# A change to a kernel

A Trainium2 kernel in Tile for eight cores. Each change is traced through the code before it is run; then its result is given, and at the end why.

## The inputs

From the reference program:

~~~python
kernel_name = 'mk_hybrid_d1_jaxref_r8_4687b9'
~~~

The reference program's inputs, by name, type and shape, before any split over the cores:

~~~text
L0_attn_a_inputs: bfloat16 [2, 1024, 512]
L0_attn_a_conv_w: bfloat16 [3, 512, 384]
L0_attn_a_conv_b: bfloat16 [384]
L0_attn_a_wq: bfloat16 [128, 16, 64]
L0_attn_a_bq: bfloat16 [16, 64]
L0_attn_a_wk: bfloat16 [128, 16, 64]
L0_attn_a_bk: bfloat16 [16, 64]
L0_attn_a_wv: bfloat16 [128, 16, 64]
L0_attn_a_bv: bfloat16 [16, 64]
L0_attn_a_wo: bfloat16 [16, 64, 128]
L0_attn_a_bo: bfloat16 [128]
L0_attn_a_proj_w: bfloat16 [128, 512]
L0_attn_a_proj_b: bfloat16 [512]
L0_attn_b_weight_qkv: bfloat16 [6144, 512]
L0_attn_b_weight_proj: bfloat16 [512, 4096]
L0_ffn_gate_w: bfloat16 [16, 512]
L0_ffn_u: bfloat16 [896, 512]
L0_ffn_g: bfloat16 [896, 512]
L0_ffn_d: bfloat16 [512, 896]
~~~

## The kernel

This version passes the check below.

~~~python
import heapq
import numpy as np
import concourse.bass as bass
import concourse.tile as tile
from concourse import mybir
from concourse.libnrt import PhysicalAddress, get_dma_mask_from_physical, logical_to_physical_core_id
from concourse.masks import make_identity
BF = mybir.dt.bfloat16
H = mybir.dt.float16
F32 = mybir.dt.float32
U32 = mybir.dt.uint32
ALU = mybir.AluOpType
AF = mybir.ActivationFunctionType
AX = mybir.AxisListType
ET = mybir.EngineType
GROUPS = [list(range(8))]
EPS = 1e-5
NEG = -1e9
def input_shard_spec():
    return {}
DVE, ACT, POOL = "DVE", "ACT", "POOL"
class Event:
    def __init__(self):
        self.t = None
class Schedule:
    def __init__(self):
        self.t, self.live, self.seq = 0.0, 0, 0
        self.free = {DVE: 0.0, ACT: 0.0, POOL: 0.0}
        self.todo = {DVE: [], ACT: [], POOL: []}
        self.heap = []
        self.fill = None
    def push(self, at, fn):
        self.seq += 1
        heapq.heappush(self.heap, (at, self.seq, fn))
    def chain(self, delay, ops, ev=None, free=0, gap=190.0, urgent=0):
        ops = list(ops)
        def run(i, at):
            eng, ns, fn = ops[i][:3]
            fn()
            self.free[eng] = at + ns
            self.push(at + ns, lambda: self.dispatch(eng, at + ns))
            done = at + (ops[i][3] if len(ops[i]) > 3 else ns)
            if i + 1 < len(ops):
                self.push(done + 130.0, lambda: ready(i + 1, done + 130.0))
                return
            if ev is not None:
                ev.t = done + 180.0
            if free:
                self.push(done, lambda: self.release(free))
        def ready(i, at):
            eng = ops[i][0]
            self.seq += 1
            heapq.heappush(self.todo[eng], (-urgent, self.seq, lambda t: run(i, t)))
            if self.free[eng] <= at:
                self.dispatch(eng, at)
        at = self.t + delay + gap
        self.push(at, lambda: ready(0, at))
    def dispatch(self, eng, at):
        if self.todo[eng] and self.free[eng] <= at:
            heapq.heappop(self.todo[eng])[2](at)
    def release(self, k):
        self.live -= k
    def advance(self):
        while self.heap and self.heap[0][0] <= self.t:
            heapq.heappop(self.heap)[2]()
    def run(self, streams):
        st = [dict(g=g, ready=self.t, wait=None) for g in streams]
        while st or self.heap:
            self.advance()
            if not st and not self.heap:
                break
            for s in st:
                if s["wait"] is not None and s["wait"].t is not None:
                    s["ready"] = max(s["ready"], s["wait"].t)
                    s["wait"] = None
            live = [s for s in st if s["wait"] is None]
            now = [s for s in live if s["ready"] <= self.t]
            if not now or self.live > 6:
                times = [s["ready"] for s in live if s["ready"] > self.t] + [h[0] for h in self.heap[:1]]
                assert times, f"streams wait for each other: {self.t} {self.live} {[s['g'].__name__ for s in st]}"
                t = max(self.t, min(times))
                if self.fill is not None and st and self.live <= 6 and t - self.t > 250.0:
                    self.fill(min(512, int((t - self.t) * 1.6)))
                self.t = t
                continue
            s = now[0]
            try:
                y = next(s["g"])
            except StopIteration:
                st.remove(s)
                continue
            if isinstance(y, Event):
                s["wait"] = y
            elif isinstance(y, tuple):
                s["ready"] = max(self.t, y[1])
            else:
                self.t += y
                s["ready"] = self.t
def cols(n):
    return n / 1.95
def kernel(tc, ins, outs):
    nc = tc.nc
    x_in = ins["L0_attn_a_inputs"]
    out = outs[0]
    edge = np.ones((8, 4, 1), np.float32)
    edge[0, 0:2] = 0.0
    edge[7, 2:4] = 0.0
    edge_t = nc.inline_tensor(edge, name="edge_mask")
    with (
        tc.sbuf_pool(name="wts", bufs=1) as wp_,
        tc.sbuf_pool(name="act", bufs=1) as ap_,
        tc.sbuf_pool(name="rot", bufs=2) as rp,
        tc.sbuf_pool(name="rot1", bufs=1) as r1,
        tc.psum_pool(name="ps", bufs=8) as pp,
        tc.sbuf_pool(name="sh", bufs=1) as sh,
    ):
        class Region:
            def __init__(self, at=0):
                self.at = at
            def tile(self, shape, dt, name):
                t = sh.tile(shape, dt, name=name, offset=self.at)
                n = int(np.prod(shape[1:])) * mybir.dt.size(dt)
                self.at += (n + 31) // 32 * 32
                return t
        aa, ab = Region(), Region()
        S = Schedule()
        chain = S.chain
        def bank(dt=F32, n=512):
            S.live += 1
            return pp.tile([128, n], dt, name="bank", tag="bank")
        cw = aa.tile([128, 12, 384], BF, name="cw")
        cwv = ins["L0_attn_a_conv_w"][:, :, :].rearrange("k (c p) f -> p (k c) f", p=128)
        def load_cw(eng, k):
            eng.dma_start(out=cw[:, 4 * k : 4 * k + 4, :], in_=cwv[:, 4 * k : 4 * k + 4, :])
        load_cw(nc.scalar, 1)
        pid = nc.sync.partition_id()
        xb = wp_.tile([128, 2, 512], BF, name="xb")
        for n in (1, 0):
            nc.sync.dma_start(out=xb[:, n, :], in_=x_in[n, bass.ds(pid * 128, 128), :])
        xh = wp_.tile([4, 512], BF, name="xh")
        lft = (pid * 128 + 1023) % 1024
        rgt = (pid * 128 + 128) % 1024
        nc.sync.dma_start(out=xh[0:2, :], in_=x_in[:, bass.ds(lft, 1), :].rearrange("n p f -> (n p) f"))
        nc.sync.dma_start(out=xh[2:4, :], in_=x_in[:, bass.ds(rgt, 1), :].rearrange("n p f -> (n p) f"))
        msk = wp_.tile([4, 1], F32, name="msk")
        nc.sync.dma_start(out=msk[:], in_=edge_t[bass.ds(pid, 1), :, :].rearrange("a p f -> (a p) f"))
        load_cw(nc.sync, 0)
        load_cw(nc.sync, 2)
        bst = wp_.tile([20, 128], BF, name="bst")
        nc.scalar.dma_start(out=bst[0:3, :], in_=ins["L0_attn_a_conv_b"][:].rearrange("(c p) -> c p", p=128))
        for i, nm in enumerate(("bq", "bv")):
            nc.scalar.dma_start(
                out=bst[3 + 8 * i : 11 + 8 * i, :],
                in_=ins["L0_attn_a_" + nm][:, :].rearrange("(c a) e -> c (a e)", a=2),
            )
        nc.scalar.dma_start(out=bst[19:20, :], in_=ins["L0_attn_a_bo"][:].unsqueeze(0))
        wqkv_a = []
        for nm in ("wq", "wk", "wv"):
            t = aa.tile([128, 1024], BF, name=nm)
            nc.sync.dma_start(out=t[:], in_=ins["L0_attn_a_" + nm][:, :, :].rearrange("d h e -> d (h e)"))
            wqkv_a.append(t)
        wq, wk, wv = wqkv_a
        wo = aa.tile([128, 8, 128], BF, name="wo")
        nc.sync.dma_start(
            out=wo[:], in_=ins["L0_attn_a_wo"][:, :, :].rearrange("(c a) e d -> (a e) c d", a=2)
        )
        pw = wp_.tile([128, 512], BF, name="pw")
        nc.sync.dma_start(out=pw[:], in_=ins["L0_attn_a_proj_w"][:, :])
        pb = wp_.tile([128, 512], BF, name="pb")
        nc.sync.dma_start(out=pb[:], in_=ins["L0_attn_a_proj_b"][:].unsqueeze(0).to_broadcast([128, 512]))
        gate = wp_.tile([128, 4, 16], BF, name="gate")
        nc.sync.dma_start_transpose(gate[:], ins["L0_ffn_gate_w"][:, :])
        gw = wp_.tile([128, 4, 896], BF, name="gw")
        uw = wp_.tile([128, 4, 896], BF, name="uw")
        dw = wp_.tile([128, 7, 512], BF, name="dw")
        nc.sync.dma_start_transpose(gw[:], ins["L0_ffn_g"][:, :])
        nc.sync.dma_start_transpose(uw[:], ins["L0_ffn_u"][:, :])
        nc.sync.dma_start_transpose(dw[:], ins["L0_ffn_d"][:, :])
        qkvT, wpT = [], []
        for g in range(8):
            t = wp_.tile([128, 4, 768], BF, name=f"qkvT{g}")
            nc.sync.dma_start_transpose(t[:], ins["L0_attn_b_weight_qkv"][g * 768 : (g + 1) * 768, :])
            qkvT.append(t)
        for g in range(8):
            t = wp_.tile([128, 4, 512], BF, name=f"wpT{g}")
            nc.sync.dma_start_transpose(t[:], ins["L0_attn_b_weight_proj"][:, g * 512 : (g + 1) * 512])
            wpT.append(t)
        ones = wp_.tile([128, 512], BF, name="ones")
        nc.vector.memset(ones[:], 1.0)
        mhalf = wp_.tile([128, 4], F32, name="mhalf")
        nc.vector.memset(mhalf[:], -0.5)
        mv0 = wp_.tile([128, 3, 2], F32, name="mv0")
        nc.vector.memset(mv0[:], 1.0)
        ident = wp_.tile([128, 128], BF, name="ident")
        make_identity(nc, ident[:])
        idh = wp_.tile([128, 128], H, name="idh")
        nc.gpsimd.tensor_copy(idh[:], ident[:])
        cm = wp_.tile([128, 128], BF, name="cm")
        nc.gpsimd.memset(cm[:], 0.0)
        nc.gpsimd.affine_select(cm[:], cm[:], pattern=[[-1, 128]], base=0, channel_multiplier=1,
                                compare_op=ALU.is_ge, fill=NEG)
        cmT = wp_.tile([128, 128], BF, name="cmT")
        nc.gpsimd.memset(cmT[:], 0.0)
        nc.gpsimd.affine_select(cmT[:], cmT[:], pattern=[[1, 128]], base=0, channel_multiplier=-1,
                                compare_op=ALU.is_ge, fill=NEG)
        mpad = [aa.tile([128, 128], H, name=f"mpad{i}") for i in range(4)]
        for i in range(4):
            nc.gpsimd.memset(mpad[i][:], 0.0)
        vaug = aa.tile([128, 2, 16, 65], H, name="vaug")
        nc.gpsimd.memset(vaug[:, :, :, 64:65], 1.0)
        warm = wp_.tile([128, 1], F32, name="warm")
        nc.scalar.activation(warm[:], mhalf[:, 0:1], AF.Exp)
        xnT = aa.tile([128, 4, 2, 130], H, name="xnT")
        xhn = aa.tile([4, 512], H, name="xhn")
        kT = [aa.tile([128, 8, 128], H, name=f"kT{n}") for n in range(2)]
        qT = [aa.tile([128, 8, 128], H, name=f"qT{n}") for n in range(2)]
        xc = [aa.tile([128, 3, 128], H, name=f"xc{n}") for n in range(2)]
        xres = [aa.tile([128, 512], F32, name=f"xres{n}") for n in range(2)]
        osb = [aa.tile([128, 1024], H, name=f"osb{n}") for n in range(2)]
        oT = [aa.tile([128, 8, 128], H, name=f"oT{n}") for n in range(2)]
        over = Region()
        pT = [(over if i < 2 else aa).tile([128, 8, 128], H, name=f"pT{i}") for i in range(4)]
        mT = [aa.tile([128, 128], H, name=f"mT{i}") for i in range(4)]
        wpad = [ap_.tile([128, 128], H, name=f"wpad{n}") for n in range(2)]
        exq = wp_.tile([128, 896], BF, name="exq")
        x1 = [ap_.tile([128, 512], F32, name=f"x1_{n}") for n in range(2)]
        x2 = [ap_.tile([128, 512], F32, name=f"x2_{n}") for n in range(2)]
        x3 = [ap_.tile([128, 512], F32, name=f"x3_{n}") for n in range(2)]
        mine = [ap_.tile([128, 512], BF, name=f"mine{n}") for n in range(2)]
        bT = wp_.tile([128, 20], F32, name="bT")
        bTb = wp_.tile([128, 8], H, name="bTb")
        b8 = wp_.tile([128, 11], F32, name="b8")
        bo2 = wp_.tile([128, 1], F32, name="bo2")
        yT = ab.tile([128, 4, 2, 128], H, name="yT")
        xd = ab.tile([128, 4, 128], H, name="xd")
        v0 = ab.tile([128, 8, 128], H, name="v0")
        v1 = ab.tile([128, 8, 128], H, name="v1")
        kd = ab.tile([128, 8, 128], H, name="kd")
        vs = ab.tile([128, 8, 128], H, name="vs")
        vd = ab.tile([128, 8, 128], H, name="vd")
        wps = ab.tile([128, 8, 512], H, name="wps")
        tv = ab.tile([128, 32, 128], H, name="tv")
        every = [ab.tile([128, 8, 512], BF, name=f"every{n}") for n in range(2)]
        qs = [ab.tile([128, 4, 128], H, name=f"qs{i}") for i in range(4)]
        def events(k):
            return [Event() for _ in range(k)]
        def ln_ops(n, xt, xn, mask=None, P=128):
            st = rp.tile([128, 6], F32, name="st")
            mv = rp.tile([128, 2], F32, name="mv")
            ve = rp.tile([128, 1], F32, name="ve")
            rs = rp.tile([128, 1], F32, name="rs")
            def scale():
                if mask is not None:
                    nc.vector.tensor_mul(rs[:P], rs[:P], mask)
                nc.vector.tensor_scalar(xn, xt, mv[:P, 0:1], rs[:P], ALU.subtract, ALU.mult)
            return [
                (DVE, 602, lambda: nc.vector.bn_stats(st[:P], xt)),
                (DVE, 75, lambda: nc.vector.bn_aggr(mv[:P], st[:P])),
                (DVE, 70, lambda: nc.vector.tensor_scalar_add(ve[:P], mv[:P, 1:2], EPS)),
                (POOL, 505, lambda: nc.gpsimd.tensor_tensor(rs[:P], ve[:P], mhalf[:P, 0:1], op=ALU.pow)),
                (DVE, 456, scale),
            ]
        def xn_tile(n):
            return rp.tile([128, 512], H, name=f"xn{n}")
        def s_T(xn, dst, ev_in, ev_out):
            yield ev_in
            pt = bank(H, 1024)
            for h in range(4):
                nc.tensor.transpose(pt[:, h * 128 : (h + 1) * 128], xn[:, h * 128 : (h + 1) * 128], idh[:])
            chain(cols(512), [(ACT, 478, lambda: nc.scalar.copy(dst, pt[:, 0:512].rearrange("p (c t) -> p c t", c=4)))],
                  ev_out, 1)
            yield cols(512)
        order = tc.manual_schedule(engines={ET.PE, ET.DVE, ET.Activation, ET.Pool})
        order.__enter__()
        pwarm = bank()
        for i in range(10):
            nc.tensor.matmul(pwarm[:], ones[:, 0:128], ones[:], start=True, stop=True)
        S.live = 0
        S.t = 3400.0
        def keep_clock(n):
            p = pp.tile([128, 512], F32, name="bank", tag="bank")
            nc.tensor.matmul(p[:, 0:n], ones[:, 0:128], ones[:, 0:n], start=True, stop=True)
        S.fill = keep_clock
        ev_n0, ev_T0, ev_c = events(2), events(2), [events(3) for _ in range(2)]
        ev_nh, ev_h, ev_b = Event(), Event(), Event()
        xn0 = [xn_tile(n) for n in range(2)]
        chain(0.0, ln_ops(1, xb[:, 1, :], xn0[1][:]), ev_n0[1], gap=550.0, urgent=1)
        chain(0.0, ln_ops(0, xb[:, 0, :], xn0[0][:]), ev_n0[0], gap=1600.0)
        chain(0.0, ln_ops(2, xh[:], xhn[:], msk[:], 4), ev_nh, gap=2700.0)
        def gconst():
            for n in range(2):
                nc.gpsimd.memset(wpad[n][:], 0.0)
            nc.gpsimd.memset(exq[:], 1.0)
            nc.gpsimd.affine_select(exq[:], exq[:], pattern=[[1, 896]], base=0, channel_multiplier=-56,
                                    compare_op=ALU.is_ge, fill=0.0)
            nc.gpsimd.affine_select(exq[:], exq[:], pattern=[[-1, 896]], base=55, channel_multiplier=56,
                                    compare_op=ALU.is_ge, fill=0.0)
        ev_x = Event()
        chain(0.0, [(POOL, 2800, gconst)], gap=5000.0)
        chain(0.0, [(POOL, 1105, lambda: nc.gpsimd.tensor_add(xres[1][:], xb[:, 1, :], pb[:])),
                    (POOL, 1105, lambda: nc.gpsimd.tensor_add(xres[0][:], xb[:, 0, :], pb[:]))], gap=10500.0)
        def s_halo():
            yield ev_nh
            pth = bank(H, 1024)
            for h in range(4):
                nc.tensor.transpose(pth[:, h * 4 : h * 4 + 4], xhn[:, h * 128 : (h + 1) * 128], idh[0:4, 0:4])
            pthv = pth[:, 0:16].rearrange("p (c s n) -> p c s n", c=4, s=2)
            def put():
                nc.vector.tensor_copy(xnT[:, :, :, 0], pthv[:, :, 0, :])
                nc.vector.tensor_copy(xnT[:, :, :, 129], pthv[:, :, 1, :])
            chain(200.0, [(DVE, 150, put)], ev_h, 1)
            yield 200.0
        def s_bias():
            yield "at", 6800.0
            pbt = bank(BF, 1024)
            nc.tensor.transpose(pbt[:, 0:20], bst[:, :], ident[0:20, 0:20])
            def put():
                nc.vector.tensor_copy(bT[:], pbt[:, 0:20])
                nc.vector.tensor_copy(bTb[:], pbt[:, 11:19])
                nc.vector.tensor_scalar_mul(b8[:, 0:1], bT[:, 0:1], 0.125)
                nc.vector.tensor_scalar_mul(b8[:, 3:11], bT[:, 3:11], 0.125)
            chain(100.0, [(DVE, 300, put)], ev_b, 1)
            yield 100.0
        def s_bo():
            yield "at", 13500.0
            pbo = bank()
            for c in range(8):
                nc.tensor.matmul(pbo[:, 0:1], wo[:, c, :], bTb[:, c : c + 1], start=(c == 0), stop=(c == 7))
            chain(250.0, [(DVE, 70, lambda: nc.vector.tensor_add(bo2[:], pbo[:, 0:1], bT[:, 19:20]))], None, 1)
            yield 250.0
        def s_conv(n):
            yield ev_T0[n]
            if n == 0:
                yield ev_h
                yield ev_b
            pcs = [bank() for _ in range(3)]
            for k in (1, 0, 2):
                if k == 0:
                    yield ev_h
                    yield ev_b
                if k == 2:
                    yield "at", 8700.0
                for c in range(3):
                    for h in range(4):
                        nc.tensor.matmul(pcs[c][:, 0:128], cw[:, 4 * k + h, c * 128 : (c + 1) * 128],
                                         xnT[:, h, n, k : k + 128], start=(k == 1 and h == 0), stop=(k == 2 and h == 3))
                    if k == 2:
                        sc_, bias = (0.125, b8[:, 0:1]) if c == 0 else (1.0, bT[:, c : c + 1])
                        chain(cols(512), [(ACT, 250, lambda c=c, sc_=sc_, bias=bias: nc.scalar.activation(
                            xc[n][:, c, :], pcs[c][:, 0:128], AF.Identity, bias=bias, scale=sc_))], ev_c[n][c], 1)
                    yield cols(512)
        ev_q, ev_k = [events(2) for _ in range(2)], [events(2) for _ in range(2)]
        ev_v = [events(2) for _ in range(2)]
        def s_qkv(n):
            def v(hh):
                pv = bank()
                nc.tensor.matmul(pv[:], xc[n][:, 2, :], wv[:, hh * 512 : (hh + 1) * 512], start=True, stop=True)
                chain(cols(512), [(ACT, 478, lambda: nc.scalar.copy(
                    vaug[:, n, hh * 8 : hh * 8 + 8, 0:64], pv[:].rearrange("p (h e) -> p h e", e=64)))],
                    ev_v[n][hh], 1)
            for hf in range(2):
                cs = slice(4 * hf, 4 * hf + 4)
                yield ev_c[n][0]
                if n == 1 and hf == 0:
                    yield "at", 9800.0
                pq = bank()
                for j in range(4):
                    c = 4 * hf + j
                    nc.tensor.matmul(pq[:, j * 128 : (j + 1) * 128], wq[:, c * 128 : (c + 1) * 128], xc[n][:, 0, :],
                                     start=True, stop=True)
                chain(cols(512), [(DVE, 600, lambda pq=pq, cs=cs: nc.vector.tensor_tensor(
                    qT[n][:, cs, :], pq[:].rearrange("p (a t) -> p a t", a=4),
                    b8[:, 3 + cs.start : 3 + cs.stop].unsqueeze(2).to_broadcast([128, 4, 128]), op=ALU.add))],
                    ev_q[n][hf], 1)
                yield cols(512)
                yield ev_c[n][1]
                if n == 1 and hf == 0:
                    yield "at", 10600.0
                pk = bank()
                for j in range(4):
                    c = 4 * hf + j
                    nc.tensor.matmul(pk[:, j * 128 : (j + 1) * 128], wk[:, c * 128 : (c + 1) * 128], xc[n][:, 1, :],
                                     start=True, stop=True)
                chain(cols(512), [(ACT, 478, lambda pk=pk, cs=cs: nc.scalar.copy(
                    kT[n][:, cs, :], pk[:].rearrange("p (a t) -> p a t", a=4)))], ev_k[n][hf], 1)
                yield cols(512)
            for hh in range(2):
                yield ev_c[n][2]
                yield "at", 11500.0
                v(hh)
                yield cols(512)
        ev_m, ev_e = [events(2) for _ in range(2)], [events(2) for _ in range(2)]
        ev_p, ev_o = [[events(2) for _ in range(2)] for _ in range(2)], [events(2) for _ in range(2)]
        ev_s = [events(2) for _ in range(2)]
        LO, HI = slice(0, 64), slice(64, 128)
        def s_score(n):
            for hf in range(2):
                i = 2 * n + hf
                yield ev_q[n][hf]
                yield ev_k[n][hf]
                sb = [bank(), bank()]
                for s in sb:
                    nc.tensor.matmul(s[:].rearrange("p (a b) -> p a b", a=4), ident[:],
                                     cm[:].unsqueeze(1).to_broadcast([128, 4, 128]), start=True, stop=False)
                for j in range(4):
                    for s, r in zip(sb, (LO, HI)):
                        nc.tensor.matmul(s[:, j * 128 : (j + 1) * 128], qT[n][r, 4 * hf + j, :],
                                         kT[n][r, 4 * hf + j, :], start=False, stop=(j == 3))
                def mx(z, s=sb, i=i):
                    nc.vector.tensor_reduce(out=mpad[i][:, 64 * z : 64 * z + 4],
                                            in_=s[z][:].rearrange("p (a b) -> p a b", a=4),
                                            axis=AX.X, op=ALU.max, negate=True)
                pe = cols(1536) + 216.0
                chain(pe, [(DVE, 1200, lambda mx=mx: (mx(0), mx(1)))], ev_m[n][hf], 2)
                yield pe
        def s_max(n):
            for hf in range(2):
                i = 2 * n + hf
                yield ev_m[n][hf]
                pm = bank(H, 1024)
                nc.tensor.transpose(pm[:, 0:128], mpad[i][:], idh[:])
                chain(cols(128), [(DVE, 131, lambda i=i, pm=pm: nc.vector.tensor_copy(mT[i][:], pm[:, 0:128]))],
                      ev_e[n][hf], 1)
                yield cols(128)
        def s_exp(n):
            for hf in range(2):
                i = 2 * n + hf
                yield ev_e[n][hf]
                sb = [bank(), bank()]
                for s in sb:
                    nc.tensor.matmul(s[:].rearrange("p (a b) -> p a b", a=4), ident[:],
                                     cmT[:].unsqueeze(1).to_broadcast([128, 4, 128]), start=True, stop=False)
                for j in range(4):
                    for s, r, o in zip(sb, (LO, HI), (0, 64)):
                        nc.tensor.matmul(s[:, j * 128 : (j + 1) * 128],
                                         ident[r, o + j : o + j + 1].to_broadcast([64, 128]), mT[i][r, :],
                                         start=False, stop=False)
                for j in range(4):
                    for s, r in zip(sb, (LO, HI)):
                        nc.tensor.matmul(s[:, j * 128 : (j + 1) * 128], kT[n][r, 4 * hf + j, :],
                                         qT[n][r, 4 * hf + j, :], start=False, stop=(j == 3))
                pe = cols(2048) + 216.0
                for z, s in enumerate(sb):
                    chain(pe, [(ACT, 478, lambda i=i, z=z, s=s: nc.scalar.activation(
                        pT[i][:, 4 * z : 4 * z + 4, :], s[:].rearrange("p (a b) -> p a b", a=4), AF.Exp))],
                        ev_p[n][hf][z], 1)
                yield pe
        def s_pv(n):
            for hf in range(2):
                i = 2 * n + hf
                ob = osb[n][:].rearrange("p (b a z e) -> p b a z e", b=2, a=4, z=2)
                for z in range(2):
                    yield ev_p[n][hf][z]
                    yield ev_v[n][hf]
                    o = bank()
                    for j in range(4):
                        nc.tensor.matmul(o[:, j * 65 : j * 65 + 65], pT[i][:, 4 * z + j, :],
                                         vaug[:, n, 8 * hf + 2 * j + z, :], start=True, stop=True)
                    ov = o[:, 0:260].rearrange("p (a e) -> p a e", e=65)
                    rc = rp.tile([128, 4, 1], F32, name="rc")
                    chain(cols(260), [
                        (DVE, 90, lambda rc=rc, ov=ov: nc.vector.reciprocal(rc[:], ov[:, :, 64:65])),
                        (DVE, 335, lambda rc=rc, ov=ov, d=ob[:, hf, :, z, :]: nc.vector.tensor_tensor(
                            d, ov[:, :, 0:64], rc[:].to_broadcast([128, 4, 64]), op=ALU.mult)),
                    ], ev_o[n][hf] if z else None, 1)
                    yield cols(260)
        ev_x1 = events(2)
        xn1 = [xn_tile(n) for n in range(2)]
        def s_out(n):
            ev_oT, ev_o2 = events(2), Event()
            for hf in range(2):
                yield ev_o[n][hf]
                pt = bank(H, 1024)
                for c in range(4):
                    cc = 4 * hf + c
                    nc.tensor.transpose(pt[:, c * 128 : (c + 1) * 128], osb[n][:, cc * 128 : (cc + 1) * 128], idh[:])
                chain(cols(512), [(ACT, 478, lambda hf=hf, pt=pt: nc.scalar.copy(
                    oT[n][:, 4 * hf : 4 * hf + 4, :], pt[:, 0:512].rearrange("p (c t) -> p c t", c=4)))],
                    ev_oT[hf], 1)
                yield cols(512)
            po = None
            for hf in range(2):
                yield ev_oT[hf]
                po = po or bank()
                for c in range(4 * hf, 4 * hf + 4):
                    nc.tensor.matmul(po[:, 0:128], wo[:, c, :], oT[n][:, c, :], start=(c == 0), stop=(c == 7))
                if hf:
                    oT2 = rp.tile([128, 128], H, name="oT2")
                    chain(cols(512), [(DVE, 200, lambda: nc.vector.tensor_scalar_add(oT2[:], po[:, 0:128], bo2[:]))],
                          ev_o2, 1)
                yield cols(512)
            yield ev_o2
            py = bank()
            nc.tensor.matmul(py[:], oT2[:], pw[:], start=True, stop=True)
            chain(cols(512), [(DVE, 602, lambda: (nc.vector.tensor_add(x1[n][:], py[:], xres[n][:]), S.release(1)))]
                  + ln_ops(n, x1[n][:], xn1[n][:]), ev_x1[n], urgent=1)
            yield cols(512)
        CH = ((0, 4), (4, 7))
        class Ffn:
            def __init__(self, n, xn, ev_x):
                self.n, self.xn, self.ev_x = n, xn, ev_x
                self.ev_T, self.ev_h = Event(), events(2)
                self.ev_g, self.ev_g0 = Event(), Event()
            def head(self):
                n = self.n
                xT = self.xT = r1.tile([128, 4, 128], H, name="xT" + str(n))
                yield from s_T(self.xn, xT[:], self.ev_x, self.ev_T)
                yield self.ev_T
                pl = bank()
                for h in range(4):
                    nc.tensor.matmul(pl[:, 0:16], xT[:, h, :], gate[:, h, :], start=(h == 0), stop=(h == 3))
                m8 = rp.tile([128, 8], F32, name="m8")
                nb = rp.tile([128, 1], F32, name="nb")
                th = rp.tile([128, 16], F32, name="th")
                mk = rp.tile([128, 16], F32, name="mk")
                def bias():
                    nc.vector.tensor_scalar(nb[:], m8[:, 0:1], m8[:, 1:2], -0.5, ALU.add, ALU.mult)
                    nc.vector.tensor_scalar(mk[:], pl[:, 0:16], m8[:, 1:2], 0.5, ALU.is_ge, ALU.mult)
                chain(50.0, [
                    (DVE, 81, lambda: nc.vector.max(m8[:], pl[:, 0:16])),
                    (DVE, 270, bias, 130),
                    (ACT, 158, lambda: nc.scalar.activation(th[:], pl[:, 0:16], AF.Tanh, bias=nb[:])),
                    (DVE, 85, lambda: nc.vector.scalar_tensor_tensor(
                        out=wpad[n][:, 0:16], in0=th[:], scalar=1.0, in1=mk[:], op0=ALU.add, op1=ALU.mult)),
                ], self.ev_g, 1, urgent=1)
                self.ev_g0.t = S.t + 50.0
                yield 50.0
            def up(self):
                n = self.n
                yield self.ev_g0
                xT = self.xT
                hh = self.hh = r1.tile([128, 7, 128], H, name="hh" + str(n))
                ev_w = Event()
                def proj(p, wt, i):
                    lo, hi = CH[i]
                    for c in range(lo, hi):
                        o = slice((c - lo) * 128, (c - lo + 1) * 128)
                        for h in range(4):
                            nc.tensor.matmul(p[:, o], wt[:, h, c * 128 : (c + 1) * 128], xT[:, h, :],
                                             start=(h == 0), stop=(h == 3))
                W = [(hi - lo) * 128 for lo, hi in CH]
                sgs = []
                for i in range(2):
                    pg = bank()
                    proj(pg, gw, i)
                    sg = rp.tile([128, 512], H, name=f"sg{n}")
                    sgs.append(sg)
                    chain(cols(4 * W[i]), [(ACT, 110 + 0.72 * W[i], lambda i=i, pg=pg: nc.scalar.activation(
                        sgs[i][:, 0 : W[i]], pg[:, 0 : W[i]], AF.Silu))], None, 1)
                    yield cols(4 * W[i])
                hu = rp.tile([128, 512], H, name=f"sw{n}")
                sw = rp.tile([128, 512], H, name=f"sw{n}")
                wT = rp.tile([128, 128], H, name=f"wT{n}")
                yield self.ev_g
                pwT = bank(H, 1024)
                nc.tensor.transpose(pwT[:, 0:128], wpad[n][:], idh[:])
                chain(cols(128), [(ACT, 158, lambda: nc.scalar.copy(wT[:], pwT[:, 0:128]))], ev_w, 1, urgent=1)
                yield cols(128)
                pu0 = bank()
                proj(pu0, uw, 0)
                chain(cols(2048), [(DVE, 600, lambda: nc.vector.tensor_mul(hu[:], sgs[0][:], pu0[:]))], None, 1)
                yield cols(2048)
                yield ev_w
                def expand(i):
                    lo, hi = CH[i]
                    p = bank()
                    for c in range(lo, hi):
                        o = slice((c - lo) * 128, (c - lo + 1) * 128)
                        nc.tensor.matmul(p[:, o], exq[:, c * 128 : (c + 1) * 128], wT[:], start=True, stop=True)
                    return p
                def hid(i):
                    lo, hi = CH[i]
                    return hh[:, lo:hi, :].rearrange("p c t -> p (c t)")
                pe0 = expand(0)
                chain(cols(512), [(DVE, 600, lambda: nc.vector.tensor_mul(hid(0), hu[:], pe0[:]))], self.ev_h[0], 1)
                yield cols(512)
                pe1 = expand(1)
                chain(cols(384), [(DVE, 470, lambda: nc.vector.tensor_mul(sw[:, 0:384], sgs[1][:, 0:384],
                                                                         pe1[:, 0:384]))], None, 1)
                yield cols(384)
                pu1 = bank()
                proj(pu1, uw, 1)
                chain(cols(1536), [(DVE, 470, lambda: nc.vector.tensor_mul(hid(1), sw[:, 0:384], pu1[:, 0:384]))],
                      self.ev_h[1], 1)
                yield cols(1536)
            def down(self, xt, dst, parts=1, tail=(), ev=None):
                w = 512 // parts
                sl = [slice(f0, f0 + w) for f0 in range(0, 512, w)]
                pys = []
                for fs in sl:
                    yield self.ev_h[0]
                    py = bank()
                    pys.append(py)
                    for c in range(4):
                        nc.tensor.matmul(py[:, fs], self.hh[:, c, :], dw[:, c, fs], start=(c == 0), stop=False)
                    yield cols(4 * w)
                for fs, py in zip(sl, pys):
                    yield self.ev_h[1]
                    for c in range(4, 7):
                        nc.tensor.matmul(py[:, fs], self.hh[:, c, :], dw[:, c, fs], start=False, stop=(c == 6))
                    chain(cols(3 * w), [(DVE, 70 + 1.04 * w, lambda fs=fs, py=py: (
                        nc.vector.tensor_add(dst[:, fs], py[:, fs], xt[:, fs]), S.release(1)))] + list(tail), ev,
                          urgent=1)
                    yield cols(3 * w)
        sc = 0.5 / float(np.sqrt(128.0))
        ev_x2, ev_y, ev_x3 = events(2), events(2), events(2)
        xn2 = [xn_tile(n) for n in range(2)]
        xn3 = [xn_tile(n) for n in range(2)]
        ev_xd, ev_kd, ev_v0, ev_v1, ev_vd = Event(), events(2), events(2), events(2), events(2)
        ev_qs, ev_pr, ev_sc, ev_tv, ev_w = events(8), events(8), events(8), events(8), events(8)
        f1 = [Ffn(n, xn1[n], ev_x1[n]) for n in range(2)]
        f2 = [Ffn(n, xn3[n], ev_x3[n]) for n in range(2)]
        QKV = [25600.0 + 2968.0 * g + 700.0 for g in range(8)]
        WP = [48400.0 + 2072.0 * g + 700.0 for g in range(8)]
        def s_down1(n):
            yield from f1[n].down(x1[n][:], x2[n][:], 1, ln_ops(n, x2[n][:], xn2[n][:]), ev_x2[n])
        def s_y(n):
            yield from s_T(xn2[n], yT[:, :, n, :], ev_x2[n], ev_y[n])
        def proj4(dst, lo, rhs, off, ev):
            yield "at", QKV[lo + 3]
            p = bank()
            for g in range(lo, lo + 4):
                o = slice((g - lo) * 128, (g - lo + 1) * 128)
                for h in range(4):
                    nc.tensor.matmul(p[:, o], qkvT[g][:, h, off : off + 128], rhs(h), start=(h == 0), stop=(h == 3))
            chain(cols(2048), [(ACT, 478, lambda: nc.scalar.copy(dst[:, lo : lo + 4, :],
                                                                 p[:].rearrange("p (g t) -> p g t", g=4)))], ev, 1)
            yield cols(2048)
        def s_kd():
            yield ev_y[1]
            yield ev_y[0]
            chain(0.0, [(DVE, 335, lambda: nc.vector.tensor_sub(xd[:], yT[:, :, 0, :], yT[:, :, 1, :]))], ev_xd,
                  gap=0.0)
            yield ev_xd
            for i in range(2):
                yield from proj4(kd, 4 * i, lambda h: xd[:, h, :], 512, ev_kd[i])
        def s_v(n, dst, ev):
            yield ev_y[n]
            for i in range(2):
                yield from proj4(dst, 4 * i, lambda h: yT[:, h, n, :], 640, ev[i])
        def s_vd():
            for i in range(2):
                yield ev_v0[i]
                yield ev_v1[i]
                gs = slice(4 * i, 4 * i + 4)
                chain(0.0, [
                    (DVE, 335, lambda gs=gs: nc.vector.tensor_sub(vd[:, gs, :], v0[:, gs, :], v1[:, gs, :])),
                ], ev_vd[i], gap=0.0)
                chain(0.0, [
                    (DVE, 335, lambda gs=gs: nc.vector.tensor_add(vs[:, gs, :], v0[:, gs, :], v1[:, gs, :])),
                ], ev_vs[i], gap=700.0)
        ev_vs = events(2)
        def s_q():
            yield ev_y[1]
            for g in range(8):
                yield "at", QKV[g]
                if g >= 4:
                    yield ev_pr[g - 4]
                p = bank()
                for j in range(4):
                    for h in range(4):
                        nc.tensor.matmul(p[:, j * 128 : (j + 1) * 128], qkvT[g][:, h, j * 128 : (j + 1) * 128],
                                         yT[:, h, 1, :], start=(h == 0), stop=(h == 3))
                chain(cols(2048), [(ACT, 478, lambda g=g, p=p: nc.scalar.copy(
                    qs[g % 4][:], p[:].rearrange("p (a t) -> p a t", a=4)))], ev_qs[g], 1)
                yield cols(2048)
        prs = [None] * 8
        def s_prod():
            for g in range(8):
                yield ev_qs[g]
                yield ev_kd[g // 4]
                if g >= 3:
                    yield ev_sc[g - 3]
                prs[g] = rp.tile([128, 4, 128], H, name="prd", bufs=3)
                chain(0.0, [(DVE, 335, lambda g=g: nc.vector.tensor_tensor(
                    prs[g][:], qs[g % 4][:], kd[:, g, :].unsqueeze(1).to_broadcast([128, 4, 128]), op=ALU.mult))],
                    ev_pr[g], gap=0.0)
        def s_scale():
            for g in range(8):
                yield ev_pr[g]
                yield ev_vd[g // 4]
                pd = bank()
                nc.tensor.matmul(pd[:], ones[:, 0:128], prs[g][:].rearrange("p a t -> p (a t)"), start=True, stop=True)
                tt = rp.tile([128, 4, 128], H, name="tt")
                ev_sc[g].t = S.t + cols(512)
                chain(cols(512), [
                    (ACT, 478, lambda tt=tt, pd=pd: (nc.scalar.activation(
                        tt[:], pd[:].rearrange("p (a t) -> p a t", a=4), AF.Tanh, scale=sc), S.release(1))),
                    (DVE, 335, lambda g=g, tt=tt: nc.vector.tensor_tensor(
                        tv[:, 4 * g : 4 * g + 4, :], tt[:], vd[:, g, :].unsqueeze(1).to_broadcast([128, 4, 128]),
                        op=ALU.mult)),
                ], ev_tv[g])
                yield cols(512)
        def s_presum():
            yield ev_y[1]
            hs = [rp.tile([128, 2, 512], H, name="hs") for _ in range(2)]
            for g in range(8):
                yield "at", WP[g] + 800.0
                h = hs[g % 2]
                def add(e, o, a, b):
                    return lambda: e.tensor_add(o, a, b)
                if g % 2 == 0:
                    e = nc.gpsimd
                    ops = [(POOL, 1105, add(e, h[:, j, :], wpT[g][:, 2 * j, :], wpT[g][:, 2 * j + 1, :]))
                           for j in range(2)]
                    ops.append((POOL, 1105, add(e, wps[:, g, :], h[:, 0, :], h[:, 1, :])))
                else:
                    e = nc.vector
                    ops = [(DVE, 602, add(e, h[:], wpT[g][:, 0:2, :], wpT[g][:, 2:4, :])),
                           (DVE, 335, add(e, wps[:, g, :], h[:, 0, :], h[:, 1, :]))]
                if g == 6:
                    ops.append((POOL, 200, lambda: [nc.gpsimd.memset(e[:, 0, 0:1], 0.0) for e in every]))
                chain(0.0, ops, ev_w[g], gap=0.0)
        def s_pa():
            pa = None
            for g in range(8):
                yield ev_v0[g // 4]
                yield ev_w[g]
                pa = pa or bank()
                nc.tensor.matmul(pa[:], v0[:, g, :], wps[:, g, :], start=(g == 0), stop=(g == 7))
                if g == 7:
                    chain(cols(512), [(DVE, 602, lambda: (nc.vector.tensor_add(x3[0][:], pa[:], x2[0][:]),
                                                          S.release(1)))]
                          + ln_ops(0, x3[0][:], xn3[0][:]), ev_x3[0], urgent=1)
                yield cols(512)
        def s_p():
            yield ev_tv[0]
            pb_ = bank()
            for g in range(8):
                yield "at", WP[g]
                yield ev_tv[g]
                for j in range(4):
                    nc.tensor.matmul(pb_[:], tv[:, 4 * g + j, :], wpT[g][:, j, :],
                                     start=(g == 0 and j == 0), stop=False)
                yield cols(2048)
            for g in range(8):
                yield ev_w[g]
                yield ev_vs[g // 4]
                nc.tensor.matmul(pb_[:], vs[:, g, :], wps[:, g, :], start=False, stop=(g == 7))
                if g == 7:
                    chain(cols(512), [(DVE, 602, lambda: (nc.vector.scalar_tensor_tensor(
                        out=x3[1][:], in0=pb_[:], scalar=0.5, in1=x2[1][:], op0=ALU.mult, op1=ALU.add), S.release(1)))]
                        + ln_ops(1, x3[1][:], xn3[1][:]), ev_x3[1], urgent=1)
                yield cols(512)
        def attention(n):
            return [s_out(n), s_pv(n), s_exp(n), s_max(n), s_score(n), s_qkv(n), s_conv(n),
                    s_T(xn0[n], xnT[:, :, n, 1:129], ev_n0[n], ev_T0[n])]
        S.run([s_presum(), s_prod(), s_vd(), s_halo(), s_bias(), s_bo(),
               s_down1(1), s_y(1), f1[1].head(), s_down1(0), s_y(0), f1[0].head(), f2[1].head(), f2[0].down(x3[0][:], mine[0][:]), f2[0].head()]
              + attention(1) + attention(0)
              + [f1[1].up(), f1[0].up(), s_kd(), s_v(0, v0, ev_v0), s_scale(), s_pa(),
                 f2[1].down(x3[1][:], mine[1][:], 2), f2[1].up(), s_p(), s_v(1, v1, ev_v1), s_q(), f2[0].up()])
        order.__exit__(None, None, None)
        pieces = [(0, slice(0, 512)), (1, slice(0, 256)), (1, slice(256, 512))]
        with tc.collective(replica_groups=GROUPS, shared_outs=[e[:] for e in every], sems=len(pieces)) as cc:
            for arm in tc.SwitchCoreId([ET.Pool, ET.SP]):
                rank = arm.logical % 8
                ph = [logical_to_physical_core_id(arm.logical - rank + r, arm.node_id_4 & 1, trn_type="TRN2")
                      for r in range(8)]
                masks = [get_dma_mask_from_physical(p, ph[0]) for p in ph]
                root = PhysicalAddress.from_phys(ph[0], node_id=arm.node_id_4)
                for i, (n, fs) in enumerate(pieces):
                    cc.remote_dma(every[n][:, rank, fs], mine[n][:, fs], remote_sem=cc.sems[i], pid=root.pnc,
                                  routing_id=root.rid, dma_engine_mask=masks[rank])
                if rank == 0:
                    for i, (n, fs) in enumerate(pieces):
                        cc.wait_inc(cc.sems[i], sum(bin(m).count("1") for m in masks), acquire=[every[n][:, :, fs]])
                    for n, fs in pieces:
                        nc.sync.dma_start(out=out[n, :, fs].rearrange("(r p) f -> p r f", p=128),
                                          in_=every[n][:, :, fs])
~~~

## The check

Each version is built for the chip and then run in the instruction-level simulator with its race detector on. The run must end, and the outputs must be finite and agree with the reference within bounds. A version can fail by a data race, a semaphore race, a deadlock, NaN or inf, wrong values, a read of memory that it has not written, or a refusal by the build. The simulator fills memory that was never written with NaN and refuses most reads of bytes that still belong to an earlier tile. Tile gives a tile its slot at its first write; tiles of one tag take their slots in the order in which the code first writes them, while other ready work may be reordered; a deadlock over slots is found when the kernel is built.

## Change 1, to the kernel above

~~~diff
--- before.py
+++ after.py
@@ -37,9 +37,12 @@
         def run(i, at):
             eng, ns, fn = ops[i][:3]
             fn()
-            self.free[eng] = at + ns
-            self.push(at + ns, lambda: self.dispatch(eng, at + ns))
             done = at + (ops[i][3] if len(ops[i]) > 3 else ns)
+            end = at + ns
+            if urgent and i + 1 < len(ops) and ops[i + 1][0] == eng:
+                end = max(end, done + 130.0)
+            self.free[eng] = end
+            self.push(end + 0.01, lambda: self.dispatch(eng, end))
             if i + 1 < len(ops):
                 self.push(done + 130.0, lambda: ready(i + 1, done + 130.0))
                 return
@@ -531,36 +534,20 @@
                 xT = self.xT
                 hh = self.hh = r1.tile([128, 7, 128], H, name="hh" + str(n))
                 ev_w = Event()
-                def proj(p, wt, i):
-                    lo, hi = CH[i]
-                    for c in range(lo, hi):
-                        o = slice((c - lo) * 128, (c - lo + 1) * 128)
-                        for h in range(4):
-                            nc.tensor.matmul(p[:, o], wt[:, h, c * 128 : (c + 1) * 128], xT[:, h, :],
-                                             start=(h == 0), stop=(h == 3))
                 W = [(hi - lo) * 128 for lo, hi in CH]
-                sgs = []
-                for i in range(2):
-                    pg = bank()
-                    proj(pg, gw, i)
-                    sg = rp.tile([128, 512], H, name=f"sg{n}")
-                    sgs.append(sg)
-                    chain(cols(4 * W[i]), [(ACT, 110 + 0.72 * W[i], lambda i=i, pg=pg: nc.scalar.activation(
-                        sgs[i][:, 0 : W[i]], pg[:, 0 : W[i]], AF.Silu))], None, 1)
-                    yield cols(4 * W[i])
-                hu = rp.tile([128, 512], H, name=f"sw{n}")
-                sw = rp.tile([128, 512], H, name=f"sw{n}")
+                sgs = [rp.tile([128, 512], H, name=f"sg{n}") for _ in range(2)]
+                sw = [rp.tile([128, 512], H, name=f"sw{n}") for _ in range(2)]
+                ex1 = r1.tile([128, 384], H, name=f"ex{n}")
                 wT = rp.tile([128, 128], H, name=f"wT{n}")
-                yield self.ev_g
-                pwT = bank(H, 1024)
-                nc.tensor.transpose(pwT[:, 0:128], wpad[n][:], idh[:])
-                chain(cols(128), [(ACT, 158, lambda: nc.scalar.copy(wT[:], pwT[:, 0:128]))], ev_w, 1, urgent=1)
-                yield cols(128)
-                pu0 = bank()
-                proj(pu0, uw, 0)
-                chain(cols(2048), [(DVE, 600, lambda: nc.vector.tensor_mul(hu[:], sgs[0][:], pu0[:]))], None, 1)
-                yield cols(2048)
-                yield ev_w
+                ev_sg, ev_sw = events(2), events(2)
+                def chunk(p, wt, i, c):
+                    o = slice((c - CH[i][0]) * 128, (c - CH[i][0] + 1) * 128)
+                    for h in range(4):
+                        nc.tensor.matmul(p[:, o], wt[:, h, c * 128 : (c + 1) * 128], xT[:, h, :],
+                                         start=(h == 0), stop=(h == 3))
+                def silu(i, pg):
+                    chain(cols(512), [(ACT, 110 + 0.72 * W[i], lambda: nc.scalar.activation(
+                        sgs[i][:, 0 : W[i]], pg[:, 0 : W[i]], AF.Silu))], ev_sg[i], 1)
                 def expand(i):
                     lo, hi = CH[i]
                     p = bank()
@@ -568,33 +555,68 @@
                         o = slice((c - lo) * 128, (c - lo + 1) * 128)
                         nc.tensor.matmul(p[:, o], exq[:, c * 128 : (c + 1) * 128], wT[:], start=True, stop=True)
                     return p
-                def hid(i):
+                def hid(i, pu):
                     lo, hi = CH[i]
-                    return hh[:, lo:hi, :].rearrange("p c t -> p (c t)")
+                    chain(cols(512), [(DVE, 70 + 1.04 * W[i], lambda: nc.vector.tensor_mul(
+                        hh[:, lo:hi, :].rearrange("p c t -> p (c t)"), sw[i][:, 0 : W[i]], pu[:, 0 : W[i]]))],
+                        self.ev_h[i], 1, urgent=1)
+                pg = bank()
+                for c in range(0, 4):
+                    chunk(pg, gw, 0, c)
+                    if c == 3:
+                        silu(0, pg)
+                    yield cols(512)
+                pg1 = bank()
+                for c in range(4, 7):
+                    if c == 6:
+                        yield self.ev_g
+                        pwT = bank(H, 1024)
+                        nc.tensor.transpose(pwT[:, 0:128], wpad[n][:], idh[:])
+                        chain(cols(128), [(ACT, 158, lambda: nc.scalar.copy(wT[:], pwT[:, 0:128]))], ev_w, 1,
+                              urgent=1)
+                        yield cols(128)
+                    chunk(pg1, gw, 1, c)
+                    if c == 6:
+                        silu(1, pg1)
+                    yield cols(512)
+                pu0 = bank()
+                for c in range(0, 2):
+                    chunk(pu0, uw, 0, c)
+                    yield cols(512)
+                yield ev_w
+                yield ev_sg[0]
+                yield ev_sg[1]
                 pe0 = expand(0)
-                chain(cols(512), [(DVE, 600, lambda: nc.vector.tensor_mul(hid(0), hu[:], pe0[:]))], self.ev_h[0], 1)
+                chain(cols(512), [(DVE, 600, lambda: nc.vector.tensor_mul(sw[0][:], sgs[0][:], pe0[:]))], ev_sw[0], 1,
+                      urgent=1)
                 yield cols(512)
                 pe1 = expand(1)
-                chain(cols(384), [(DVE, 470, lambda: nc.vector.tensor_mul(sw[:, 0:384], sgs[1][:, 0:384],
-                                                                         pe1[:, 0:384]))], None, 1)
+                chain(cols(384), [(ACT, 371, lambda: nc.scalar.copy(ex1[:], pe1[:, 0:384])),
+                                  (DVE, 250, lambda: nc.vector.tensor_mul(sw[1][:, 0:384], sgs[1][:, 0:384], ex1[:]))],
+                      ev_sw[1], 1, urgent=1)
                 yield cols(384)
+                for c in range(2, 4):
+                    chunk(pu0, uw, 0, c)
+                    if c == 3:
+                        yield ev_sw[0]
+                        hid(0, pu0)
+                    yield cols(512)
                 pu1 = bank()
-                proj(pu1, uw, 1)
-                chain(cols(1536), [(DVE, 470, lambda: nc.vector.tensor_mul(hid(1), sw[:, 0:384], pu1[:, 0:384]))],
-                      self.ev_h[1], 1)
-                yield cols(1536)
+                for c in range(4, 7):
+                    chunk(pu1, uw, 1, c)
+                    if c == 6:
+                        yield ev_sw[1]
+                        hid(1, pu1)
+                    yield cols(512)
             def down(self, xt, dst, parts=1, tail=(), ev=None):
                 w = 512 // parts
                 sl = [slice(f0, f0 + w) for f0 in range(0, 512, w)]
-                pys = []
                 for fs in sl:
                     yield self.ev_h[0]
                     py = bank()
-                    pys.append(py)
                     for c in range(4):
                         nc.tensor.matmul(py[:, fs], self.hh[:, c, :], dw[:, c, fs], start=(c == 0), stop=False)
                     yield cols(4 * w)
-                for fs, py in zip(sl, pys):
                     yield self.ev_h[1]
                     for c in range(4, 7):
                         nc.tensor.matmul(py[:, fs], self.hh[:, c, :], dw[:, c, fs], start=False, stop=(c == 6))
@@ -746,7 +768,7 @@
             return [s_out(n), s_pv(n), s_exp(n), s_max(n), s_score(n), s_qkv(n), s_conv(n),
                     s_T(xn0[n], xnT[:, :, n, 1:129], ev_n0[n], ev_T0[n])]
         S.run([s_presum(), s_prod(), s_vd(), s_halo(), s_bias(), s_bo(),
-               s_down1(1), s_y(1), f1[1].head(), s_down1(0), s_y(0), f1[0].head(), f2[1].head(), f2[0].down(x3[0][:], mine[0][:]), f2[0].head()]
+               f1[1].head(), f1[0].head(), s_down1(1), s_y(1), s_down1(0), s_y(0), f2[1].head(), f2[0].down(x3[0][:], mine[0][:]), f2[0].head()]
               + attention(1) + attention(0)
               + [f1[1].up(), f1[0].up(), s_kd(), s_v(0, v0, ev_v0), s_scale(), s_pa(),
                  f2[1].down(x3[1][:], mine[1][:], 2), f2[1].up(), s_p(), s_v(1, v1, ev_v1), s_q(), f2[0].up()])
~~~

### Trace

1. The hunks in order.
   - `run` in `Schedule`: after an urgent op whose successor uses the same engine, the engine stays reserved 130 ns more, and the dispatch event moves to `end + 0.01`. It touches emission order only.
   - `up`: `sgs` and `sw` become lists (tags `sg{n}`, `sw{n}`, 2 slots each). A new `ex1` sits in `r1` (tag `ex{n}`, [128,384] fp16). `ev_sg` and `ev_sw` are new, and projections yield per 128-column chunk.
   - The rest of `up`: the expansion multiplies before the up projection, with a new ACT copy from PSUM to `ex1`.
   - `down`: both halves of the contraction run per slice, and `pys` is gone.
   - The stream list moves both `f1` heads ahead of the `s_down1` streams.

2. Can the reservation lose an op? `done + 130.0` is both `end` and the successor's ready time, the same float. `ready` is pushed at `end`, dispatch at `end + 0.01`, so the successor is in `todo` first. In `ready`, `self.free[eng] <= at` holds and it runs. The later `dispatch(eng, end)` finds `free > end` and does nothing. If a different urgent op is popped first, that op's own dispatch serves the successor. For `(DVE, 270, bias, 130)` the successor is ACT, so `end = at + ns` as before. Nothing is stranded.

3. Does the changed DVE order break a two-slot tag? Three LN chains open the run.
   - `ln(1)`: stats 3950–4552, aggr 4682–4757, add 4887–4957.
   - `ln(0)` stats start at 5000. `ln(1)` scale runs 5722–6178, then `ln(0)` aggr to 6253, then the halo's stats.
   - When the third `st` and `mv` are first written, the readers of the first pair are already emitted: two live, two slots.
   
   Later LNs form one serial chain per `n`, so at most two overlap.

4. The tag `rc` needs more care. If three reciprocals came before the first multiply on DVE, the third would wait on a slot freed behind it. A long reservation is the urgent add plus LN, about 1740 ns. By rough trip, `x1[1]` does this near 24–26 µs, while `pv(0)` comes after `exp(0)`, near 28–30 µs. `down(1)` does it past 32 µs. During `pv(0)` the new urgent ops are single multiplies of 250 to 600 ns. Reciprocals come in pairs 133 ns apart, with the next pair about 850 ns later, so a pair's multiplies go out first. These times are estimates, which leaves a small risk rather than a finding.

5. Who writes the bytes of each new name? `silu(i)` writes `sgs[i]`, and the expansion follows `yield ev_sg[0]` and `yield ev_sg[1]`. `wT` is written by the ACT copy before `yield ev_w`. `sw[0]` is written before `ev_sw[0]`, and only then does `hid(0, pu0)` read it. `ex1` is written at all 384 columns, then read by the next op of its own chain, which fills `sw[1][:, 0:384]`; `hid(1)` reads just that width. First writes run `sg[0]`, `sg[1]`, `sw[0]`, `sw[1]`, matching tile order. The second `Ffn` reuses them only after `x3`, beyond the first one's last readers.

6. Are the operands legal? Each new `tensor_mul` has one PSUM input (`pe0`, `pu`) or none. The Trainium skill's PSUM page permits VectorE one PSUM tensor input. ScalarE reads `pe1` from PSUM and writes fp16 to SBUF, where the 4-byte PSUM write rule does not apply. No GpSimd op touches PSUM.

7. Does splitting a projection disturb accumulation? In `chunk` each column group runs h = 0..3 with `start=(h == 0)` and closes before the next opens in that bank. For `pu0`, c=0,1 finish, then `pe0` and `pe1` write other banks, then c=2,3 clear the bits but not the data. The PSUM page says exactly that of `first_mm`, so finished columns survive. `py` holds one open group across `yield self.ev_h[1]`, alone in its bank.

8. Can eight banks run out? `run` resumes streams only at `live <= 6`; a resume takes at most two, bar the unchanged early conv. Banks held across waits after conv: one per `up`, one per `down`, one `po`, about five together. While `pu0` is held, `ev_w` and the `ev_sg` events need no further bank. While `pg1` is held, `ev_g` belongs to a chain already queued when `ev_g0.t` is set. The new `down` holds one bank where the old two-part form held two. No circular wait appears.

9. Space: `ex0` and `ex1` add 2 × 768 = 1536 bytes per partition, so the pools are summed.
   - `wts`: 108,960 through `wpT`, plus `ones` 1024, small tiles 64, `ident`, `idh`, `cm` and `cmT` 1024, `warm` 32, `exq` 1792, biases 224 = 113,120.
   - `act`: 512 + 12,288 + 2048 = 14,848.
   - `rot`: LN 256, xn 4096, rc 64, oT2 512, head 384, sg 4096, sw 4096, wT 1024, prd 3072, tt 2048, hs 4096 = 23,744.
   - `rot1`: 2048 + 3584 + 1536 = 7168.
   - `sh`: the larger region `aa` is 52,832; `ab` is 50,176.
   
   The total is 211,712. The SBUF page gives about 208 KiB usable, leaving about 1,100 bytes. It fits, narrowly; a few 32-byte constants would fit too.

10. Regions overlay: `yT` at offset 0 shares bytes with `pT[0]` of `n=0`. Could the faster `up(1)` write `yT` before `pv(0)` reads `pT[0]`? `up(1)` begins near 27.4 µs and needs 14 chunks of 263 ns plus expansion, so it ends past 31.6 µs. Then come `down`, the LN and a transpose, near 35 µs. `pv(0)` has PE priority and ends earlier. `v0` and `kd` are held to `QKV[3]`, 35.2 µs. The overlay order stands.

11. Stream order: the heads wait on `ev_x1` and the downs on `ev_h`, so listing heads first alters priority only. The collective still sends `mine` after its `down` writes it.

12. The riskiest new access is the reuse of slots under reordered DVE emission, chiefly `rc`; the spacing of pairs in `s_pv` closes it by estimate. The new read of `sw[0]` is closed by `yield ev_sw[0]`. The margin of about 1,100 bytes is the other risk. No certain fault was found, so the forecast is a pass.

Verdict before the run: it passes the check (chance of passing: 77 in 100).

### Result

The version passed the check.

## Why change 1 passed

A near version read memory that it had not written, or went out of bounds:

~~~text
concourse.bass_interp.WorkerFailure: Worker process crashed during simulation: 1 (exit code 1), 2 (exit code 1), 3 (exit code 1), 4 (exit code 1), 5 (exit code 1), 6 (exit code 1), 7 (exit code 1), 8 (exit code 1)
Worker 1 raised RuntimeError: Attempt to read data for sbuf tensor sw1_817 (id: 155) accessed memory that's uninitialized
(The other workers' errors are in this exception's `raised`, and on stderr.)
~~~

From that version to this one:

~~~diff
--- before.py
+++ after.py
@@ -540,4 +540,5 @@
                 ex1 = r1.tile([128, 384], H, name=f"ex{n}")
                 wT = rp.tile([128, 128], H, name=f"wT{n}")
+                ev_sg, ev_sw = events(2), events(2)
                 def chunk(p, wt, i, c):
                     o = slice((c - CH[i][0]) * 128, (c - CH[i][0] + 1) * 128)
@@ -547,5 +548,5 @@
                 def silu(i, pg):
                     chain(cols(512), [(ACT, 110 + 0.72 * W[i], lambda: nc.scalar.activation(
-                        sgs[i][:, 0 : W[i]], pg[:, 0 : W[i]], AF.Silu))], None, 1)
+                        sgs[i][:, 0 : W[i]], pg[:, 0 : W[i]], AF.Silu))], ev_sg[i], 1)
                 def expand(i):
                     lo, hi = CH[i]
@@ -584,6 +585,8 @@
                     yield cols(512)
                 yield ev_w
+                yield ev_sg[0]
+                yield ev_sg[1]
                 pe0 = expand(0)
-                chain(cols(512), [(DVE, 600, lambda: nc.vector.tensor_mul(sw[0][:], sgs[0][:], pe0[:]))], None, 1,
+                chain(cols(512), [(DVE, 600, lambda: nc.vector.tensor_mul(sw[0][:], sgs[0][:], pe0[:]))], ev_sw[0], 1,
                       urgent=1)
                 yield cols(512)
@@ -591,9 +594,10 @@
                 chain(cols(384), [(ACT, 371, lambda: nc.scalar.copy(ex1[:], pe1[:, 0:384])),
                                   (DVE, 250, lambda: nc.vector.tensor_mul(sw[1][:, 0:384], sgs[1][:, 0:384], ex1[:]))],
-                      None, 1)
+                      ev_sw[1], 1, urgent=1)
                 yield cols(384)
                 for c in range(2, 4):
                     chunk(pu0, uw, 0, c)
                     if c == 3:
+                        yield ev_sw[0]
                         hid(0, pu0)
                     yield cols(512)
@@ -602,4 +606,5 @@
                     chunk(pu1, uw, 1, c)
                     if c == 6:
+                        yield ev_sw[1]
                         hid(1, pu1)
                     yield cols(512)
~~~

The easiest place to break is the emission order of `sw`. Inside `tc.manual_schedule` an op's place among the instructions is set when `run` calls `fn()`, and `dispatch` pops urgent ops first. Nothing in `chain` itself orders one chain's read after another chain's write.

`hid(1, pu1)` reads `sw[1][:, 0:384]`, which a different chain writes in two hops: the ACT copy to `ex1`, then a DVE multiply. In the near version that chain had no event and was not urgent, while `hid` was urgent. Its read could therefore be emitted before the write, and the simulator stopped with "sbuf tensor sw1_817 ... accessed memory that's uninitialized". The message does not say which `sw1` tile it was, but the code leaves the second of a pair. The write of `sw[0]` was urgent like `hid(0, pu0)` and was queued earlier, so `todo` pops it first; only the write of `sw[1]` had the lower priority.

In the passing version the multiply ends in `ev_sw[1], 1, urgent=1`. `run` sets `ev.t` only after the last `fn()`, and `yield ev_sw[1]` stands before `hid(1, pu1)`. The write is thus always emitted first, and Tile can order the read after it. `yield ev_sw[0]` and the two `ev_sg` yields do the same for `sw[0]` and `sgs`. The rule comes from the code, and the near run confirms it.

On a chip. No chip run of this version is shown, and a pass in the simulator leaves that open.

The trace in hindsight. Step 5 looked in the right place: it follows `sw[0]` from write through event to read. For `sw[1]` it checks only the width and never names `yield ev_sw[1]`, the event that decided the matter.

Step 8 is false in "one per `up`, one per `down`, one `po`, about five together". `s_pa` also keeps `pa`, and `s_p` keeps `pb_`, across yields, and each `s_out(n)` has its own `po`.

Step 4's "next pair about 850 ns later" is a guess. `s_exp` alone charges `cols(2048) + 216.0`, about 1266 ns, per half.

Step 12 ranks `rc` above the `sw` reads, while the near run failed on `sw`. Step 10 also rests on estimated times. Step 1's "become lists" holds for `sw` alone, since `sgs` was a list before.

Recounted, step 9's 211,712 bytes and about 1,100 left are right. The pass settles the doubts about `rc` slots, banks, space and the overlay for this build.

To carry over. When a change splits a producer and its consumer into separately queued chains with different urgency, check that an event, set after the producer is emitted, is yielded on before the consumer is queued.
